# A change to a kernel

A Trainium2 kernel in raw Bass. Each change is traced through the code before it is run; then its result is given, and at the end why.

## The inputs

From the reference program:

~~~python
kernel_name = 'mk_audio_tower_d1_tok_audfeat1024_r4_892d62'
~~~

The reference program's inputs, by name, type and shape:

~~~text
x: float32 [128, 256, 8]
L0_tok_conv_w: float32 [8, 64, 16]
L0_tok_emb_w: float32 [256, 512]
L0_tok_emb_b: float32 [256]
L0_attn_Wq: float32 [256, 256]
L0_attn_bq: float32 [256]
L0_attn_Wl: float32 [256, 64]
L0_attn_bl: float32 [64]
L0_attn_Wk: float32 [64, 256]
L0_attn_bk: float32 [256]
L0_attn_Wv: float32 [64, 256]
L0_attn_bv: float32 [256]
L0_attn_Wo: float32 [256, 256]
L0_attn_bo: float32 [256]
L0_ffn_router_weight: float32 [16, 256]
L0_ffn_e_bias: float32 [16]
L0_ffn_gate_w: float32 [16, 128, 256]
L0_ffn_up_w: float32 [16, 128, 256]
L0_ffn_down_w: float32 [16, 256, 128]
L0_ffn_sh_gate_w: float32 [256, 256]
L0_ffn_sh_up_w: float32 [256, 256]
L0_ffn_sh_down_w: float32 [256, 256]
~~~

## The kernel

This version passes the check below. Parts that the changes do not touch are left out, as marked.

~~~python
from contextlib import ExitStack
import concourse.bass as bass
from concourse import mybir
F32 = mybir.dt.float32
F32R = mybir.dt.float32r
BF16 = mybir.dt.bfloat16
I32 = mybir.dt.int32
U32 = mybir.dt.uint32
ALU = mybir.AluOpType
ACT = mybir.ActivationFunctionType
AX_X = mybir.AxisListType.X
P = 128
TOK = 2048
SEQ = 16
D = 256
KD = D // P
CH = 512
NCH = TOK // CH
NT = CH // P
NTT = TOK // P
Q = 32
NQ = P // Q
NB = 2 * NQ * NT * 2
NE = 16
NSH = 2
NU = NE + NSH
NGRP, TOPG, TOPK = 4, 2, 4
EPG = NE // NGRP
SCALE = 16 ** -0.5
ROUTE_SCALE = 2.5
EPS = 1e-5
BIG = 3.4028234e38
R = TOK + P
ROW = D + NE
TILES = 80
PAIRS = TILES // 2
GRP = 16
SKIP = 1 << 20
C_BQ, C_BL, C_BK, C_BV, C_EVEN, C_ODD, NCOL = 0, 2, 3, 5, 7, 8, 9
W_Q, W_L, W_K, W_V, W_O, W_R, W_END = 0, 512, 768, 1024, 1280, 1792, 1824
XB, YB, XT = 6, 4, 3
GAP_SHARED, TAIL_SHARED = (0, 1, 2, 3), ()
ROUTE_OPS, SLOT_OPS, TAB_OPS = 20, 8, 9
STEPS = 15
LATER = 6
SCATTER_AT = STEPS - LATER
def order():
    for i in range(LATER * (NCH - 1) + STEPS):
        for c in reversed(range(NCH)):
            if 0 <= i - LATER * c < STEPS:
                yield i - LATER * c, c
def tower(nc, x_t, tok_w, attn_w, ffn_w, cols, rows, tri, ident, out_t, comb_d):
    at = {"end": (nc.sbuf_base + 63) // 64 * 64}
    def sb(name, shape, dt=F32, over=None, skip=0):
        size = 2 if dt == BF16 else 4
        for n in shape[1:]:
            size *= n
        start = at[over] + skip if over else at["end"]
        at[name] = start
        if not over:
            at["end"] += (size + 31) // 32 * 32
        assert start + size <= nc.sbuf_usable_end, (name, start, size)
        return nc.alloc_sbuf_tensor_at(name, shape, dt, offset=start)
    with ExitStack() as ctx:
        def sem(name):
            return ctx.enter_context(nc.semaphore(name))
        def pair(name):
            return sem(name + "0"), sem(name + "1")
        def psum(name, shape):
            return ctx.enter_context(nc.psum_tensor(name, shape, F32))
        xs = nc.dram_tensor("xs", (NE * R + P, ROW), F32, kind="Internal").ap()
        yr = nc.dram_tensor("yr", (TOK * TOPK, D), F32, kind="Internal").ap()
        ffn = sb("ffn", [P, NU, 3 * D])
        aw = sb("aw", [P, W_END])
        xn2t = sb("xn2t", [P, KD, TOK])
        hres = sb("hres", [P, NTT, D])
        w_tok = sb("w_tok", [P, D])
        ident_s = sb("ident_s", [P, P])
# ... lines 79 to 89 left out
        before = sb("before", [P, P], BF16)
        ones = sb("ones", [P, P], BF16)
        er1 = sb("er1", [P, NE])
        thr = sb("thr", [P, NE])
        upto = sb("upto", [P, NE, NE])
        kcol = sb("kcol", [P, 2])
        tok4 = sb("tok4", [P, NTT])
        rstd = sb("rstd", [P, 2, 6, NT])
        zero = sb("zero", [P, ROW])
        m_bf = sb("m_bf", [P, NTT, NE], BF16)
        m_sum = sb("m_sum", [P, NCH, NE], BF16)
        w_sel = sb("w_sel", [P, NTT, NE])
        wj = sb("wj", [P, NTT, TOPK])
        idx = sb("idx", [P, NTT, TOPK], U32)
        cnt = sb("cnt", [P, 3, NE])
        tab_f = sb("tab_f", [P, 4])
        tab = sb("tab", [1, 2, TILES], I32)
        zrow = sb("zrow", [1, NE], I32)
        def two(name, shape, dt=F32, over=None, skip=0):
            return [sb(f"{name}{i}", shape, dt, over and f"{over}{i}", skip) for i in range(2)]
        at["phase"] = at["end"]
# ... lines 111 to 120 left out
        p32 = two("p32", [P, NB, Q])
        xn2 = two("xn2", [P, NT, ROW])
# ... lines 123 to 130 left out
        masked = two("masked", [P, NT, NE + 8])
        top = two("top", [P, NT, 8])
        found = two("found", [P, NT, NE + 8])
        sel = two("sel", [P, NT, NE])
        slot = two("slot", [P, NT, NE])
        slots = two("slots", [P, NT, 8])
        which = two("which", [P, NT, TOPK, NE], over="p32")
        jay = two("jay", [P, NT, NE])
        emb_s = sb("emb_s", [P, 4 * (D + Q)], over="pt0")
        it = sb("it", [P, NB * SEQ], I32, over="pt1")
        grid = sb("grid", [P, NE, NE], over="which0")
        at["b"] = at["phase"]
        def after(name, shape, dt=F32):
            t = sb(name, shape, dt, over="b")
            size = 4
            for n in shape[1:]:
                size *= n
            at["b"] += (size + 31) // 32 * 32
            return t
        ps = [psum(f"ps{i}", [P, 4, 512]) for i in range(2)]
        sg_s = after("sg_s", [P, 2, CH])
        h_s = after("h_s", [P, 2, NSH, CH])
        xb = after("xb", [P, XB, 2, ROW])
        xts = after("xts", [P, XT, 2, KD, P])
        g_s = after("g_s", [P, 2, 2, P])
        hb = after("hb", [P, 2, 2, P])
        hts = after("hts", [P, 2, 2, P])
        ys = after("ys", [P, YB, 2, D])
        yidx = after("yidx", [P, YB, 2], U32)
        at["b"] = at["xb"]
        yl = after("yl", [P, NTT, TOPK, D])
        acc = after("acc", [P, 3, D])
        part = after("part", [P, 3, D])
        out_s = after("out_s", [P, 2, KD, CH])
        tok_in, small_in, aw_in, dummy_in, zero_in = (sem(x) for x in ("tok_in", "small_in", "aw_in", "dummy_in", "zero_in"))
        x_in, scat, ffn_in = pair("x_in"), pair("scat"), sem("ffn_in")
        iotas, consts, pool_consts, half_done = sem("iotas"), sem("consts"), sem("pool_consts"), sem("half_done")
        wtok_mm, wtok_done, brow_mm, brow_done = sem("wtok_mm"), sem("wtok_done"), sem("brow_mm"), sem("brow_done")
        h0_mm, h0_done, h0_bo = sem("h0_mm"), sem("h0_done"), sem("h0_bo")
# ... lines 170 to 174 left out
        p_done, p_odd, pt_done, pv_mm, ot_odd, ot_done = (sem(x) for x in ("p_done", "p_odd", "pt_done", "pv_mm", "ot_odd", "ot_done"))
        wo_mm, h1_done, lg_mm, lg_exp = (sem(x) for x in ("wo_mm", "h1_done", "lg_mm", "lg_exp"))
        route, sel_done, rank_mm, slot_step, slot_done, rows_ready = (sem(x) for x in ("route", "sel_done", "rank_mm", "slot_step", "slot_done", "rows_ready"))
        cnt_mm, tab_step, tab_tr, tab_done = (sem(x) for x in ("cnt_mm", "tab_step", "tab_tr", "tab_done"))
        sh_mm, sh_silu, sh_gated, sh_down, sh_added = (sem(x) for x in ("sh_mm", "sh_silu", "sh_gated", "sh_down", "sh_added"))
        xb_in = [sem(f"xb_in{i}") for i in range(XB)]
        y_out = [sem(f"y_out{i}") for i in range(YB)]
        tx, xt_done, gu_mm, g_done, h_done, th, ht_done, dn_mm, y_done, yidx_done = (
            sem(x) for x in ("tx", "xt_done", "gu_mm", "g_done", "h_done", "th", "ht_done", "dn_mm", "y_done", "yidx_done"))
        yl_in = [sem(f"yl_in{i}") for i in range(NTT)]
        acc_step, acc_done, part_done, acc_mm, out_act, out_dve = (sem(x) for x in ("acc_step", "acc_done", "part_done", "acc_mm", "out_act", "out_dve"))
        stored = pair("stored")
        block = ctx.enter_context(nc.Block())
        def bc(ap, n):
            return ap.unsqueeze(len(ap.shape)).to_broadcast([*ap.shape, n])
        def flat(ap):
            return ap.rearrange("p a b -> p (a b)")
        def spread(ap, n):
            return ap.unsqueeze(2).to_broadcast([ap.shape[0], ap.shape[1], n, ap.shape[2]])
        def tile_cols(t):
            return slice(t * P, t * P + P)
        def four(c):
            return slice(c * NT, c * NT + NT)
        def h_bank(p):
            return ps[p % 2][:, 3 - p % 2, 0:2 * P]
        def token_major(c, b):
            return ps[c % 2][:, b:b + 2, :].rearrange("p b (t d) -> p (b t) d", d=D)
        def columns(expert):
            w = ffn[:, :, :].rearrange("p u n -> p (u n)")
            gu = w[:, bass.ds((expert + NSH) * 3 * D, 2 * D)].rearrange("p (a k i) -> p k a i", a=2, k=KD)
            return gu, w[:, bass.ds((expert + NSH) * 3 * D + 2 * D, D)]
        shared = (*GAP_SHARED, *TAIL_SHARED)
        def of_pair(b, j0, j1):
            return b[:, :, :].rearrange("p g (x j) -> p (g x) j", j=Q)[:, :, j0:j1]
        def of_head(b, h):
            return b[:, :, :].rearrange("p r (x h i) -> p r x h i", h=2, i=Q)[:, :, :, h, :]
        def by_block(ap):
            return ap[:, :, :].rearrange("p m (t r i) -> p r (m t) i", r=NQ, i=Q)
        def load_tab(engine, r, a, b, top):
            return nc.values_load_multi_w_load_instructions(
                tab[0:1, r, a:b], engines=[engine], min_val=0, max_val=top,
                skip_runtime_bounds_check_because="the table is clamped to this range where it is made")[1]
        @block.sync
        def _(sp):
            def load_x(c):
                if c > 1:
                    sp.wait_ge(h0_mm, c - 1)
                sp.dma_start(x_s[c % 2][:, :], x_t[:, c * CH:(c + 1) * CH]).then_inc(x_in[c % 2], 16)
            sp.dma_start(emb_s[:, :], tok_w).then_inc(tok_in, 16)
            load_x(0)
            sp.dma_start(col[:, :], cols).then_inc(small_in, 16)
            sp.dma_start(row[:, :], rows).then_inc(small_in, 16)
            sp.dma_start(ident_s[:, :], ident).then_inc(small_in, 16)
            sp.dma_start(tri_s[:, :], tri).then_inc(small_in, 16)
            sp.dma_start(aw[:, :], attn_w).then_inc(aw_in, 16)
            load_x(1)
            sp.wait_ge(pool_consts, 1)
            sp.dma_start(xs[NE * R:NE * R + P, :], zero[:, :]).then_inc(dummy_in, 16)
            load_x(2)
            for u in range(NU):
                sp.dma_start(ffn[:, u, :], ffn_w[u]).then_inc(ffn_in, 16)
            load_x(3)
            sp.wait_ge(tab_done, 2)
            at_e = nc.values_load_multi_w_load_instructions(
                zrow[0:1, :], engines=[sp.engine], min_val=0, max_val=NE * R,
                skip_runtime_bounds_check_because="e * R + a count of at most TOK tokens")[1]
            for e in range(NE):
                sp.dma_start(xs[bass.ds(at_e[e], P), :], zero[:, :]).then_inc(zero_in, 16)
            for i in range(2):
                sp.wait_ge(scat[i], 16 * NT * TOPK * (NCH // 2))
            sp.wait_ge(zero_in, 16 * NE)
            sp.wait_ge(dummy_in, 16)
            sp.wait_ge(slot_step, SLOT_OPS * NCH)
            for p in range(PAIRS):
                if p % (GRP // 2) == 0:
                    base = load_tab(sp.engine, 1, 2 * p, 2 * p + GRP, NE * R)
                if p >= XB:
                    sp.wait_ge(tx, p - XB + 1)
                    sp.wait_ge(yidx_done, p - XB + 1)
                for j in range(2):
                    sp.dma_start(xb[:, p % XB, j, :], xs[bass.ds(base[2 * p % GRP + j], P), :]).then_inc(xb_in[p % XB], 16)
            for s in range(YB):
                sp.wait_ge(y_out[s], 32 * (PAIRS // YB))
            for t in range(NTT):
                sp.dma_start(yl[:, t, :, :], yr[t * P * TOPK:(t + 1) * P * TOPK, :].rearrange("(p j) d -> p j d", j=TOPK)).then_inc(yl_in[t], 16)
            for c in range(NCH):
                sp.wait_ge(out_act, c + 1)
                sp.wait_ge(out_dve, c + 1)
                sp.dma_start(out_t[:, :, c * CH:(c + 1) * CH], out_s[:, c % 2, :, :]).then_inc(stored[c % 2], 16)
            for i in range(2):
                sp.wait_ge(stored[i], 16 * NCH // 2)
        @block.tensor
        def _(pe):
# ... lines 268 to 365 left out
            def table():
                pe.wait_ge(tab_step, TAB_OPS)
                for j in range(2):
                    last = pe.transpose(ps[1][0:1, 2, 128 + j * P:128 + j * P + TILES], tab_f[0:TILES, j:j + 1], ident_s[0:TILES, 0:TILES])
                last.then_inc(tab_tr, 1)
# ... lines 371 to 409 left out
            def transpose_h(p):
                pe.wait_ge(h_done, p + 1)
                if p > 1:
                    pe.wait_ge(ht_done, p - 1)
                for j in range(2):
                    last = pe.transpose(h_bank(p)[:, j * P:(j + 1) * P], hb[:, p % 2, j, :], ident_s[:, :])
                last.then_inc(th, 1)
# ... lines 417 to 446 left out
            pe.wait_ge(tab_done, 2)
            pe.wait_ge(sh_added, len(GAP_SHARED))
            transpose_x(0)
            transpose_x(1)
# ... lines 451 to 457 left out
                    transpose_x(p + 2)
                if p:
                    down(p - 1, held[p - 1])
                transpose_h(p)
            down(PAIRS - 1, held[PAIRS - 1])
            pe.wait_ge(y_done, PAIRS)
            for t in range(NTT):
                c = t // NT
                pe.wait_ge(acc_done, t + 1)
                pe.wait_ge(part_done, t + 1)
                if c > 1:
                    pe.wait_ge(out_act, c - 1)
                    pe.wait_ge(out_dve, c - 1)
                for k in range(KD):
                    for a, src in enumerate((acc, part)):
                        last = pe.matmul(ps[1 - c % 2][:, 2 + k, tile_cols(t % NT)], src[:, t % 3, k * P:(k + 1) * P], ident_s[:, :], start=a == 0, stop=a == 1)
                last.then_inc(acc_mm, 1)
        @block.scalar
        def _(act):
            def step(s, c):
                i, n, b = c % 2, c + 1, ps[c % 2]
                cols_c = slice(c * CH, (c + 1) * CH)
                if s == 0:
                    act.wait_ge(h0_mm, n)
                    act.activation(hres[:, four(c), :], token_major(c, 0), ACT.Relu).then_inc(h0_done, 1)
                if s in (1, 10):
                    a = int(s == 10)
                    act.wait_ge(ln_nmr[a], n)
                    dst = xn2[i] if a else xn[i]
                    if a and c > 1:
                        act.wait_ge(scat[i], 16 * NT * TOPK * (c // 2))
                    for t in range(2):
                        last = act.activation(dst[:, t, 0:D], hres[:, c * NT + t, :], ACT.Identity, bias=rstd[:, i, 5, t:t + 1], scale=rstd[:, i, 2, t:t + 1])
                    last.then_inc(xn_act[a], 1)
                if s in (2, 11):
                    a = int(s == 11)
                    for k in range(KD):
                        act.wait_ge(xn_tr[a], KD * c + k + 1)
                        act.activation(xn2t[:, k, cols_c] if a else xnt[i][:, k, :], b[:, 2 * a + k, :], ACT.Copy).then_inc(xnt_done[a], 1)
                if s == 3:
                    act.wait_ge(lat_mm, n)
                    act.activation(lat[i][:, :], b[:, 2, :], ACT.Identity, bias=col[:, C_BL:C_BL + 1], scale=1.0).then_inc(lat_done, 1)
                    for m in range(KD):
                        act.wait_ge(q_mm, KD * c + m + 1)
                        act.activation(q_s[i][:, m, :], b[:, m, :], ACT.Identity, bias=bq_s[:, m:m + 1], scale=SCALE).then_inc(q_done, 1)
                if s == 4:
                    for m in range(KD):
                        act.wait_ge(k_mm, KD * c + m + 1)
                        for h in range(2):
                            last = act.activation(keo[i][:, m, h, :], b[:, 3 - m, :], ACT.Identity, bias=bk_e[:, h, m:m + 1], scale=mask[h])
                        last.then_inc(k_done, 1)
                    act.wait_ge(v_mm, n)
                    act.activation(v_s[i][:, :, :], token_major(c, 0), ACT.Copy).then_inc(v_done, 1)
                if s == 5:
                    act.wait_ge(sc_mm, n)
                    act.activation(sd[i][:, :, :], of_pair(b, 0, SEQ), ACT.Identity, bias=0.0, scale=even).then_inc(sc_even, 1)
                if s == 6:
                    act.wait_ge(sm_sub, n)
                    act.activation(sd[i][:, :, :], sd[i][:, :, :], ACT.Exp).then_inc(sm_exp, 1)
                    act.wait_ge(p_done, n)
                    act.activation(p32[i][:, :, 0:SEQ], sd[i][:, :, :], ACT.Identity, bias=0.0, scale=even)
                    act.activation(p32[i][:, :, SEQ:Q], sd[i][:, :, :], ACT.Identity, bias=0.0, scale=odd).then_inc(p_odd, 1)
                if s == 8:
                    act.wait_ge(pv_mm, n)
                    act.activation(by_block(ot[i]), of_head(b, 1), ACT.Identity, bias=0.0, scale=odd).then_inc(ot_odd, 1)
                if s == 12:
                    act.wait_ge(lg_mm, n)
                    act.activation(flat(score[i][:, :, :]), b[:, 2, 0:NT * NE], ACT.Exp, scale=-1.0).then_inc(lg_exp, 1)
            def shared_half(j):
                for u in range(NSH):
                    n = j * NSH + u
                    act.wait_ge(sh_mm, 2 * n + 1)
                    if n >= 2:
                        act.wait_ge(sh_gated, n - 1)
                    act.activation(sg_s[:, u, :], ps[0][:, 2 * u, :], ACT.Silu).then_inc(sh_silu, 1)
            def evict_x(p):
                act.wait_ge(tx, p + 1)
                if p >= XT:
                    act.wait_ge(gu_mm, p - XT + 1)
                act.activation(xts[:, p % XT, :, :, :].rearrange("p j k n -> p (j k n)"), ps[0][:, 0, :], ACT.Copy).then_inc(xt_done, 1)
            def evict_y(p):
                act.wait_ge(dn_mm, p + 1)
                if p >= YB:
                    act.wait_ge(y_out[p % YB], 32 * (p // YB))
                act.activation(ys[:, p % YB, :, :].rearrange("p j d -> p (j d)"), ps[1][:, p % 2, :], ACT.Copy).then_inc(y_done, 1)
            act.wait_ge(wtok_mm, 1)
            act.activation(w_tok[:, :], ps[0][:, 2, 0:D], ACT.Copy).then_inc(wtok_done, 1)
            act.wait_ge(small_in, 64)
            act.activation(row_h[:, :], row[0:1, 0:D], ACT.Copy).then_inc(half_done, 1)
            act.wait_ge(consts, 2)
            for s, c in order():
# ... lines 549 to 553 left out
            for p in range(PAIRS):
                act.wait_ge(gu_mm, p + 1)
                if p > 1:
                    act.wait_ge(h_done, p - 1)
                act.activation(g_s[:, p % 2, :, :], ps[0][:, 1 + p % 2, :].rearrange("p (j a i) -> p j a i", j=2, a=2)[:, :, 0, :], ACT.Silu).then_inc(g_done, 1)
                if p + 2 < PAIRS:
                    evict_x(p + 2)
                if p:
                    evict_y(p - 1)
            evict_y(PAIRS - 1)
            for t in range(NTT):
                c = t // NT
                act.wait_ge(yl_in[t], 16)
                if t > 2:
                    act.wait_ge(acc_mm, t - 2)
                act.activation(part[:, t % 3, :], yl[:, t, 3, :], ACT.Copy, scale=wj[:, t, 3:4]).then_inc(part_done, 1)
                if t % NT == NT - 1:
                    act.wait_ge(acc_mm, t + 1)
                    if c > 1:
                        act.wait_ge(stored[c % 2], 16 * (c // 2))
                    act.activation(out_s[:, c % 2, 0, :], ps[1 - c % 2][:, 2, :], ACT.Copy).then_inc(out_act, 1)
        @block.vector
        def _(dve):
            def norm_stats(a, c):
                i, n = c % 2, c + 1
                for t in range(NT):
                    last = dve.bn_stats(bn[i][:, t, :], hres[:, c * NT + t, :])
                last.then_inc(ln_bn[a], 1)
                dve.wait_ge(ln_bn[a], n)
                for t in range(NT):
                    last = dve.bn_aggr(mv[i][:, t, :], bn[i][:, t, :])
                last.then_inc(ln_mv[a], 1)
                dve.wait_ge(ln_mv[a], n)
                dve.tensor_scalar(rstd[:, i, 4, :], mv[i][:, :, 0], -1.0, None, ALU.mult).then_inc(ln_neg[a], 1)
            def step(s, c):
                i, n, b = c % 2, c + 1, ps[c % 2]
                cols_c = slice(c * CH, (c + 1) * CH)
                if s == 1:
                    dve.wait_ge(h0_done, n)
                    norm_stats(0, c)
                if s == 5:
                    dve.wait_ge(sc_even, n)
                    dve.scalar_tensor_tensor(sd[i][:, :, :], of_pair(b, SEQ, Q), odd, sd[i][:, :, :], ALU.mult, ALU.add).then_inc(sc_done, 1)
                    dve.wait_ge(sc_done, n)
                    dve.tensor_reduce(mx[i][:, :], sd[i][:, :, :], AX_X, ALU.max).then_inc(sm_max, 1)
                    dve.wait_ge(sm_max, n)
                    dve.tensor_tensor(sd[i][:, :, :], sd[i][:, :, :], bc(mx[i][:, :], SEQ), ALU.subtract).then_inc(sm_sub, 1)
                if s == 6:
                    dve.wait_ge(sm_exp, n)
                    dve.tensor_reduce(rc[i][:, 0, :], sd[i][:, :, :], AX_X, ALU.add).then_inc(sm_sum, 1)
                    dve.wait_ge(sm_sum, n)
                    dve.reciprocal(rc[i][:, 0, :], rc[i][:, 0, :]).then_inc(sm_rc, 1)
                    dve.wait_ge(sm_rc, n)
                    dve.tensor_tensor(sd[i][:, :, :], sd[i][:, :, :], bc(rc[i][:, 0, :], SEQ), ALU.mult).then_inc(p_done, 1)
                if s == 7:
                    dve.wait_ge(p_odd, n)
                    dve.transpose(flat(pt[i][:, :, :]), flat(p32[i][:, :, :])).then_inc(pt_done, 1)
                if s == 8:
                    dve.wait_ge(ot_odd, n)
                    for r in range(NQ):
                        out = by_block(ot[i])[:, r, :, :]
                        last = dve.scalar_tensor_tensor(out, of_head(b, 0)[:, r, :, :], even, out, ALU.mult, ALU.add)
                    last.then_inc(ot_done, 1)
                if s == 9:
                    dve.wait_ge(wo_mm, n)
                    dve.wait_ge(h0_bo, n)
                    dve.tensor_tensor(hres[:, four(c), :], token_major(c, 0), hres[:, four(c), :], ALU.add).then_inc(h1_done, 1)
                    dve.wait_ge(h1_done, n)
                    norm_stats(1, c)
                if s == 13:
                    routing(c)
                if s == 14:
                    slots_of(c)
            def routing(c):
                i = c % 2
                done = [ROUTE_OPS * c]
                def follow(ins):
                    done[0] += 1
                    ins.then_inc(route, 1)
                    dve.wait_ge(route, done[0])
# ... lines 634 to 667 left out
                with nc.allow_low_precision("counts of at most four"):
                    dve.tensor_reduce(m_sum[:, c, :], m_bf[:, four(c), :].rearrange("p t e -> p e t"), AX_X, ALU.add).then_inc(sel_done, 1)
                w = w_sel[:, four(c), :]
                tot = g[:, 2, :, 0]
                follow(dve.tensor_tensor(w, sel[i][:, :, :], z[:, :, :], ALU.mult))
                follow(dve.tensor_reduce(tot, w, AX_X, ALU.add))
                follow(dve.tensor_scalar(tot, tot, 1e-20, None, ALU.add))
                follow(dve.reciprocal(tot, tot))
                follow(dve.scalar_tensor_tensor(w, w, ROUTE_SCALE, bc(tot, NE), ALU.mult, ALU.mult))
                assert done[0] == ROUTE_OPS * (c + 1)
            def slots_of(c):
                i, b = c % 2, ps[c % 2]
                done = [SLOT_OPS * c]
                def follow(ins):
                    done[0] += 1
                    ins.then_inc(slot_step, 1)
                    dve.wait_ge(slot_step, done[0])
                four_of = slots[i][:, :, 0:TOPK]
                dve.wait_ge(rank_mm, c + 1)
                follow(dve.tensor_tensor(slot[i][:, :, :], b[:, 3, 0:NT * NE].rearrange("p (t e) -> p t e", t=NT), er1[:, :].unsqueeze(1).to_broadcast([P, NT, NE]), ALU.add))
                dve.sem_inc(slot_done, 1)
                follow(dve.tensor_tensor(slot[i][:, :, :], slot[i][:, :, :], sel[i][:, :, :], ALU.mult))
                for t in range(NT):
                    last = dve.max(slots[i][:, t, :], slot[i][:, t, :])
                follow(last)
                dve.tensor_scalar(idx[:, four(c), :], four_of, -1.0, None, ALU.add)
                by_expert = which[i][:, :, :, :].rearrange("p t a b -> p t (a b)").rearrange("p t (e j) -> p t e j", j=TOPK)
                follow(dve.tensor_tensor(by_expert, four_of.unsqueeze(2).to_broadcast([P, NT, NE, TOPK]), bc(slot[i][:, :, :], TOPK), ALU.is_gt))
                follow(dve.tensor_reduce(jay[i][:, :, :], by_expert, AX_X, ALU.add))
                if c > 1:
                    dve.wait_ge(scat[i], 16 * NT * TOPK * (c // 2))
                dve.tensor_tensor(xn2[i][:, :, D:ROW].bitcast(U32), jay[i][:, :, :], bc(tok4[:, four(c)], NE), ALU.add).then_inc(rows_ready, 1)
                if c == NCH - 1:
                    table(b)
                by_rank = which[i][:, :, :, :]
                follow(dve.tensor_tensor(by_rank, bc(four_of, NE), spread(slot[i][:, :, :], TOPK), ALU.is_equal))
                follow(dve.tensor_tensor(by_rank, by_rank, spread(w_sel[:, four(c), :], TOPK), ALU.mult))
                follow(dve.tensor_reduce(wj[:, four(c), :], by_rank, AX_X, ALU.add))
                assert done[0] == SLOT_OPS * (c + 1)
            def table(b):
                done = [0]
                def follow(ins):
                    done[0] += 1
                    ins.then_inc(tab_step, 1)
                    dve.wait_ge(tab_step, done[0])
                n_e, c_e, s_e = (cnt[:, j, :] for j in range(3))
                dve.wait_ge(cnt_mm, 1)
                follow(dve.tensor_copy(n_e, b[:, 2, 0:NE]))
                dve.scalar_tensor_tensor(zrow[0:1, :], cnt[0:1, 0, :], -1.0, er1[0:1, :], ALU.add, ALU.add).then_inc(tab_done, 1)
                follow(dve.tensor_tensor(grid[:, :, :], bc(n_e, NE), thr[:, :].unsqueeze(1).to_broadcast([P, NE, NE]), ALU.is_gt))
                follow(dve.tensor_reduce(c_e, grid[:, :, :], AX_X, ALU.add))
                follow(dve.tensor_tensor(grid[:, :, :], upto[:, :, :], c_e.unsqueeze(1).to_broadcast([P, NE, NE]), ALU.mult))
                follow(dve.tensor_reduce(s_e, grid[:, :, :], AX_X, ALU.add))
                past, jump = grid[:, 0, :], grid[:, 1, :]
                dve.tensor_scalar(past, s_e, kcol[:, 0:1], None, ALU.is_le)
                follow(dve.tensor_scalar(jump, c_e, -float(P), float(R), ALU.mult, ALU.add))
                follow(dve.tensor_tensor(jump, past, jump, ALU.mult))
                dve.tensor_reduce(tab_f[:, 2:3], past, AX_X, ALU.add)
                follow(dve.tensor_reduce(tab_f[:, 3:4], jump, AX_X, ALU.add))
                dve.tensor_scalar(tab_f[:, 0:1], tab_f[:, 2:3], float(NE - 1), None, ALU.min)
                follow(dve.tensor_scalar(tab_f[:, 1:2], tab_f[:, 3:4], kcol[:, 1:2], float(NE * R), ALU.add, ALU.min))
                assert done[0] == TAB_OPS
                dve.wait_ge(tab_tr, 1)
                dve.tensor_copy(tab[0:1, :, :], b[0:1, 2, P:3 * P].rearrange("p (r k) -> p r k", r=2)[:, :, 0:TILES]).then_inc(tab_done, 1)
            def shared_half(j):
                for u in range(NSH):
# ... lines 734 to 736 left out
                    if j > 1:
                        dve.wait_ge(sh_down, j - 1)
                    dve.tensor_tensor(h_s[:, j % 2, u, :], sg_s[:, u, :], ps[0][:, 2 * u + 1, :], ALU.mult).then_inc(sh_gated, 1)
            def shared_add(j):
                c = shared[j]
                dve.wait_ge(sh_down, j + 1)
                dve.tensor_tensor(hres[:, four(c), :], token_major(1, 0), hres[:, four(c), :], ALU.add).then_inc(sh_added, 1)
            def where(p, experts):
                dve.wait_ge(xb_in[p % XB], 32 * (p // XB + 1))
                if p >= YB:
                    dve.wait_ge(y_out[p % YB], 32 * (p // YB))
                for j in range(2):
                    last = dve.tensor_copy(yidx[:, p % YB, j:j + 1], xb[:, p % XB, j, :].bitcast(U32)[:, bass.ds(experts[2 * p % GRP + j] + D, 1)])
                last.then_inc(yidx_done, 1)
            def iota_consts():
                dve.wait_ge(iotas, 1)
                dve.tensor_scalar(before[:, :], it[:, 0:P], 0.0, None, ALU.is_gt)
                dve.tensor_scalar(upto[:, :, :].rearrange("p a b -> p (a b)"), it[:, P:P + NE * NE], 0.0, None, ALU.is_ge)
                for dst, at_it in ((er1, 384), (thr, 400), (tok4, 418)):
                    dve.tensor_copy(dst[:, :], it[:, at_it:at_it + NE])
                dve.tensor_copy(kcol[:, :], it[:, 416:418])
            for i in range(2):
                dve.memset(rstd[:, i, 3, :], EPS)
                dve.memset(rstd[:, i, 1, :], -0.5)
                dve.memset(masked[i][:, :, NE:NE + 8], -BIG)
# ... lines 762 to 767 left out
            dve.tensor_scalar(bk_e[:, 0, :], col[:, C_BK:C_BK + KD], even, None, ALU.mult)
            dve.tensor_scalar(bk_e[:, 1, :], col[:, C_BK:C_BK + KD], odd, None, ALU.mult).then_inc(consts, 1)
            for s, c in order():
                if s == 5 and c == 0:
# ... lines 772 to 781 left out
            for p in range(PAIRS):
                if p % (GRP // 2) == 0:
                    experts = load_tab(dve.engine, 0, 2 * p, 2 * p + GRP, NE - 1)
                dve.wait_ge(g_done, p + 1)
                if p > 1:
                    dve.wait_ge(th, p - 1)
                dve.tensor_tensor(hb[:, p % 2, :, :], g_s[:, p % 2, :, :], ps[0][:, 1 + p % 2, :].rearrange("p (j a i) -> p j a i", j=2, a=2)[:, :, 1, :],
                                  ALU.mult).then_inc(h_done, 1)
                dve.wait_ge(th, p + 1)
                if p > 1:
                    dve.wait_ge(dn_mm, p - 1)
                dve.tensor_copy(flat(hts[:, p % 2, :, :]), h_bank(p)).then_inc(ht_done, 1)
                where(p, experts)
            for t in range(0, NTT, 2):
                for j in range(TOPK - 1):
                    for x in (t, t + 1):
                        if j == 0:
                            dve.wait_ge(yl_in[x], 16)
                            if x > 2:
                                dve.wait_ge(acc_mm, x - 2)
                        else:
                            dve.wait_ge(acc_step, 4 * (t // 2) + 2 * (j - 1) + x - t + 1)
                        dve.scalar_tensor_tensor(acc[:, x % 3, :], yl[:, x, j, :], wj[:, x, j:j + 1], hres[:, x, :] if j == 0 else acc[:, x % 3, :],
                                                 ALU.mult, ALU.add).then_inc(acc_done if j == TOPK - 2 else acc_step, 1)
                if (t + 2) % NT == 0:
                    c = t // NT
                    dve.wait_ge(acc_mm, t + 2)
                    if c > 1:
                        dve.wait_ge(stored[c % 2], 16 * (c // 2))
                    dve.tensor_copy(out_s[:, c % 2, 1, :], ps[1 - c % 2][:, 3, :]).then_inc(out_dve, 1)
        @block.gpsimd
        def _(pool):
            def norm(a, c):
                i, n = c % 2, c + 1
                pool.wait_ge(ln_mv[a], n)
                pool.tensor_tensor(rstd[:, i, 0, :], mv[i][:, :, 1], rstd[:, i, 3, :], ALU.add).then_inc(ln_var[a], 1)
                pool.wait_ge(ln_var[a], n)
                pool.tensor_tensor(rstd[:, i, 2, :], rstd[:, i, 0, :], rstd[:, i, 1, :], ALU.pow).then_inc(ln_rs[a], 1)
                pool.wait_ge(ln_rs[a], n)
                pool.wait_ge(ln_neg[a], n)
                pool.tensor_tensor(rstd[:, i, 5, :], rstd[:, i, 4, :], rstd[:, i, 2, :], ALU.mult).then_inc(ln_nmr[a], 1)
                pool.wait_ge(ln_nmr[a], n)
                dst = xn2[i] if a else xn[i]
                if a and c > 1:
                    pool.wait_ge(scat[i], 16 * NT * TOPK * (c // 2))
                for t in range(2, NT):
                    last = pool.tensor_scalar(dst[:, t, 0:D], hres[:, c * NT + t, :], rstd[:, i, 2, t:t + 1], rstd[:, i, 5, t:t + 1], ALU.mult, ALU.add)
                last.then_inc(xn_pool[a], 1)
            def step(s, c):
                i, n = c % 2, c + 1
                if s in (1, 10):
                    norm(int(s == 10), c)
                if s == 3:
                    pool.wait_ge(brow_done, 1)
                    pool.wait_ge(xn_act[0], n)
                    pool.wait_ge(xn_pool[0], n)
                    pool.tensor_tensor(hres[:, four(c), :], hres[:, four(c), :], brow[:, :].unsqueeze(1).to_broadcast([P, NT, D]), ALU.add).then_inc(h0_bo, 1)
            def scatter(c, t):
                pool.wait_ge(rows_ready, c + 1)
                for j in range(TOPK):
                    pool.indirect_dma_start(xs, bass.IndirectOffsetOnAxis(ap=idx[:, c * NT + t, j:j + 1], axis=0), xn2[c % 2][:, t, :], None,
                                            bounds_check=NE * R - 1, oob_is_err=False).then_inc(scat[c % 2], 16)
            def iotas_of():
                for pattern, base, per_row, a, n in (([[1, P]], 0, -1, 0, P), ([[1, NE], [-1, NE]], 0, 0, P, NE * NE), ([[R, NE]], 1, 0, 384, NE),
                                                     ([[P, NE]], 0, 0, 400, NE), ([[0, 1]], 0, 1, 416, 1), ([[0, 1]], 0, P, 417, 1),
                                                     ([[TOPK * P, NTT]], 0, TOPK, 418, NTT)):
                    last = pool.iota(it[:, a:a + n], pattern, base=base, channel_multiplier=per_row)
                last.then_inc(iotas, 1)
            pool.memset(zero[:, 0:D], 0.0)
            pool.iota(zero[:, D:ROW].bitcast(I32), [[1, NE]], base=SKIP, channel_multiplier=NE).then_inc(pool_consts, 1)
            pool.wait_ge(consts, 1)
            for s, c in order():
                step(s, c)
                if s == 1 and c == 0:
                    iotas_of()
                if c > 0 and SCATTER_AT <= s < SCATTER_AT + NT:
                    scatter(c - 1, s - SCATTER_AT)
            for t in range(NT):
                scatter(NCH - 1, t)
            for p in range(PAIRS):
                pool.wait_ge(yidx_done, p + 1)
                pool.wait_ge(y_done, p + 1)
                for j in range(2):
                    pool.indirect_dma_start(yr, bass.IndirectOffsetOnAxis(ap=yidx[:, p % YB, j:j + 1], axis=0), ys[:, p % YB, j, :], None,
                                            bounds_check=TOK * TOPK - 1, oob_is_err=False).then_inc(y_out[p % YB], 16)
def kernel(**inputs):
    import numpy as np
    import concourse.bacc as bacc
    from concourse.bass_utils import run_bass_kernel_spmd
    g = {k: np.asarray(v) for k, v in inputs.items()}
    C, F, PER = g["L0_tok_conv_w"].shape
# ... lines 873 to 877 left out
    tok = np.concatenate([emb, conv.reshape(P, -1)], 1)
# ... lines 879 to 883 left out
    experts = []
# ... lines 885 to 893 left out
    rows = np.concatenate([g["L0_tok_emb_b"], g["L0_attn_bo"], g["L0_ffn_e_bias"]])
# ... lines 895 to 899 left out
    args = [nc.dram_tensor(n, a.shape, F32, kind="ExternalInput").ap() for n, a in arrays.items()]
    out = nc.dram_tensor("out_t", (D, TOK), F32, kind="ExternalOutput").ap()
    comb_d = nc.dram_tensor("comb_d", (NE, CH), F32, kind="Internal").ap()
# ... lines 903 to 906 left out
~~~

## The check

Each version is built for the chip and then run in the instruction-level simulator with its race detector on. The run must end, and the outputs must be finite and agree with the reference within bounds. A version can fail by a data race, a semaphore race, a deadlock, NaN or inf, wrong values, a read of memory that it has not written, or a refusal by the build. The simulator fills memory that was never written with NaN and refuses most reads of bytes that still belong to an earlier tile.

## Change 1, to the kernel above

~~~diff
--- before.py
+++ after.py
@@ -31,16 +31,16 @@
 EPS = 1e-5
 BIG = 3.4028234e38
 R = TOK + P
-ROW = D + NE
+ROW = D + 1 + NE
+NACC = 2
 TILES = 80
 PAIRS = TILES // 2
 GRP = 16
-SKIP = 1 << 20
 C_BQ, C_BL, C_BK, C_BV, C_EVEN, C_ODD, NCOL = 0, 2, 3, 5, 7, 8, 9
 W_Q, W_L, W_K, W_V, W_O, W_R, W_END = 0, 512, 768, 1024, 1280, 1792, 1824
 XB, YB, XT = 6, 4, 3
 GAP_SHARED, TAIL_SHARED = (0, 1, 2, 3), ()
-ROUTE_OPS, SLOT_OPS, TAB_OPS = 20, 8, 9
+ROUTE_OPS, SLOT_OPS, TAB_OPS = 20, 3, 9
 STEPS = 15
 LATER = 6
 SCATTER_AT = STEPS - LATER
@@ -69,7 +69,7 @@
         def psum(name, shape):
             return ctx.enter_context(nc.psum_tensor(name, shape, F32))
         xs = nc.dram_tensor("xs", (NE * R + P, ROW), F32, kind="Internal").ap()
-        yr = nc.dram_tensor("yr", (TOK * TOPK, D), F32, kind="Internal").ap()
+        ya = [nc.dram_tensor(f"ya{a}", (TOK + P, D), F32, kind="Internal").ap() for a in range(NACC)]
         ffn = sb("ffn", [P, NU, 3 * D])
         aw = sb("aw", [P, W_END])
         xn2t = sb("xn2t", [P, KD, TOK])
@@ -93,13 +93,12 @@
         thr = sb("thr", [P, NE])
         upto = sb("upto", [P, NE, NE])
         kcol = sb("kcol", [P, 2])
-        tok4 = sb("tok4", [P, NTT])
+        tok = sb("tok", [P, NTT])
         rstd = sb("rstd", [P, 2, 6, NT])
         zero = sb("zero", [P, ROW])
         m_bf = sb("m_bf", [P, NTT, NE], BF16)
         m_sum = sb("m_sum", [P, NCH, NE], BF16)
         w_sel = sb("w_sel", [P, NTT, NE])
-        wj = sb("wj", [P, NTT, TOPK])
         idx = sb("idx", [P, NTT, TOPK], U32)
         cnt = sb("cnt", [P, 3, NE])
         tab_f = sb("tab_f", [P, 4])
@@ -134,11 +133,9 @@
         sel = two("sel", [P, NT, NE])
         slot = two("slot", [P, NT, NE])
         slots = two("slots", [P, NT, 8])
-        which = two("which", [P, NT, TOPK, NE], over="p32")
-        jay = two("jay", [P, NT, NE])
         emb_s = sb("emb_s", [P, 4 * (D + Q)], over="pt0")
         it = sb("it", [P, NB * SEQ], I32, over="pt1")
-        grid = sb("grid", [P, NE, NE], over="which0")
+        grid = sb("grid", [P, NE, NE], over="p320")
         at["b"] = at["phase"]
         def after(name, shape, dt=F32):
             t = sb(name, shape, dt, over="b")
@@ -156,11 +153,9 @@
         hb = after("hb", [P, 2, 2, P])
         hts = after("hts", [P, 2, 2, P])
         ys = after("ys", [P, YB, 2, D])
-        yidx = after("yidx", [P, YB, 2], U32)
+        yw = after("yw", [P, YB, 2])
         at["b"] = at["xb"]
-        yl = after("yl", [P, NTT, TOPK, D])
-        acc = after("acc", [P, 3, D])
-        part = after("part", [P, 3, D])
+        yl = after("yl", [P, NTT, NACC, D])
         out_s = after("out_s", [P, 2, KD, CH])
         tok_in, small_in, aw_in, dummy_in, zero_in = (sem(x) for x in ("tok_in", "small_in", "aw_in", "dummy_in", "zero_in"))
         x_in, scat, ffn_in = pair("x_in"), pair("scat"), sem("ffn_in")
@@ -178,11 +173,12 @@
         cnt_mm, tab_step, tab_tr, tab_done = (sem(x) for x in ("cnt_mm", "tab_step", "tab_tr", "tab_done"))
         sh_mm, sh_silu, sh_gated, sh_down, sh_added = (sem(x) for x in ("sh_mm", "sh_silu", "sh_gated", "sh_down", "sh_added"))
         xb_in = [sem(f"xb_in{i}") for i in range(XB)]
-        y_out = [sem(f"y_out{i}") for i in range(YB)]
-        tx, xt_done, gu_mm, g_done, h_done, th, ht_done, dn_mm, y_done, yidx_done = (
-            sem(x) for x in ("tx", "xt_done", "gu_mm", "g_done", "h_done", "th", "ht_done", "dn_mm", "y_done", "yidx_done"))
-        yl_in = [sem(f"yl_in{i}") for i in range(NTT)]
-        acc_step, acc_done, part_done, acc_mm, out_act, out_dve = (sem(x) for x in ("acc_step", "acc_done", "part_done", "acc_mm", "out_act", "out_dve"))
+        y_out = [pair(f"y_out{i}_") for i in range(YB)]
+        tx, xt_done, gu_mm, g_done, h_done, th, ht_done, dn_mm, y_done, yw_done = (
+            sem(x) for x in ("tx", "xt_done", "gu_mm", "g_done", "h_done", "th", "ht_done", "dn_mm", "y_done", "yw_done"))
+        yl_in = [sem(f"yl_in{i}") for i in range(NCH)]
+        ya_set = sem("ya_set")
+        acc_mm, out_act, out_dve = (sem(x) for x in ("acc_mm", "out_act", "out_dve"))
         stored = pair("stored")
         block = ctx.enter_context(nc.Block())
         def bc(ap, n):
@@ -203,6 +199,8 @@
             w = ffn[:, :, :].rearrange("p u n -> p (u n)")
             gu = w[:, bass.ds((expert + NSH) * 3 * D, 2 * D)].rearrange("p (a k i) -> p k a i", a=2, k=KD)
             return gu, w[:, bass.ds((expert + NSH) * 3 * D + 2 * D, D)]
+        def by_tile(rows, t, n):
+            return rows[t * P:(t + n) * P, :].rearrange("(t p) d -> p t d", p=P)
         shared = (*GAP_SHARED, *TAIL_SHARED)
         def of_pair(b, j0, j1):
             return b[:, :, :].rearrange("p g (x j) -> p (g x) j", j=Q)[:, :, j0:j1]
@@ -230,6 +228,8 @@
             load_x(1)
             sp.wait_ge(pool_consts, 1)
             sp.dma_start(xs[NE * R:NE * R + P, :], zero[:, :]).then_inc(dummy_in, 16)
+            for a in range(1, NACC):
+                sp.dma_start(by_tile(ya[a], 0, NTT), zero[:, 0:D].unsqueeze(1).to_broadcast([P, NTT, D])).then_inc(ya_set, 16)
             load_x(2)
             for u in range(NU):
                 sp.dma_start(ffn[:, u, :], ffn_w[u]).then_inc(ffn_in, 16)
@@ -250,13 +250,19 @@
                     base = load_tab(sp.engine, 1, 2 * p, 2 * p + GRP, NE * R)
                 if p >= XB:
                     sp.wait_ge(tx, p - XB + 1)
-                    sp.wait_ge(yidx_done, p - XB + 1)
+                    for j in range(2):
+                        sp.wait_ge(y_out[(p - XB) % YB][j], 16 * ((p - XB) // YB + 1))
                 for j in range(2):
                     sp.dma_start(xb[:, p % XB, j, :], xs[bass.ds(base[2 * p % GRP + j], P), :]).then_inc(xb_in[p % XB], 16)
+                if 0 < p <= len(shared):
+                    sp.wait_ge(sh_added, p)
+                    sp.dma_start(by_tile(ya[0], shared[p - 1] * NT, NT), hres[:, four(shared[p - 1]), :]).then_inc(ya_set, 16)
             for s in range(YB):
-                sp.wait_ge(y_out[s], 32 * (PAIRS // YB))
-            for t in range(NTT):
-                sp.dma_start(yl[:, t, :, :], yr[t * P * TOPK:(t + 1) * P * TOPK, :].rearrange("(p j) d -> p j d", j=TOPK)).then_inc(yl_in[t], 16)
+                for j in range(2):
+                    sp.wait_ge(y_out[s][j], 16 * (PAIRS // YB))
+            for c in range(NCH):
+                for a in range(NACC):
+                    sp.dma_start(yl[:, four(c), a, :], by_tile(ya[a], c * NT, NT)).then_inc(yl_in[c], 16)
             for c in range(NCH):
                 sp.wait_ge(out_act, c + 1)
                 sp.wait_ge(out_dve, c + 1)
@@ -461,17 +467,17 @@
                 transpose_h(p)
             down(PAIRS - 1, held[PAIRS - 1])
             pe.wait_ge(y_done, PAIRS)
-            for t in range(NTT):
-                c = t // NT
-                pe.wait_ge(acc_done, t + 1)
-                pe.wait_ge(part_done, t + 1)
+            for c in range(NCH):
+                pe.wait_ge(yl_in[c], 16 * NACC)
                 if c > 1:
                     pe.wait_ge(out_act, c - 1)
                     pe.wait_ge(out_dve, c - 1)
                 for k in range(KD):
-                    for a, src in enumerate((acc, part)):
-                        last = pe.matmul(ps[1 - c % 2][:, 2 + k, tile_cols(t % NT)], src[:, t % 3, k * P:(k + 1) * P], ident_s[:, :], start=a == 0, stop=a == 1)
-                last.then_inc(acc_mm, 1)
+                    for t in range(NT):
+                        for a in range(NACC):
+                            last = pe.matmul(ps[1 - c % 2][:, 2 + k, tile_cols(t)], yl[:, c * NT + t, a, k * P:(k + 1) * P], ident_s[:, :],
+                                             start=a == 0, stop=a == NACC - 1)
+                    last.then_inc(acc_mm, 1)
         @block.scalar
         def _(act):
             def step(s, c):
@@ -538,8 +544,12 @@
             def evict_y(p):
                 act.wait_ge(dn_mm, p + 1)
                 if p >= YB:
-                    act.wait_ge(y_out[p % YB], 32 * (p // YB))
-                act.activation(ys[:, p % YB, :, :].rearrange("p j d -> p (j d)"), ps[1][:, p % 2, :], ACT.Copy).then_inc(y_done, 1)
+                    for j in range(2):
+                        act.wait_ge(y_out[p % YB][j], 16 * (p // YB))
+                act.wait_ge(yw_done, p + 1)
+                for j in range(2):
+                    last = act.activation(ys[:, p % YB, j, :], ps[1][:, p % 2, j * D:(j + 1) * D], ACT.Copy, scale=yw[:, p % YB, j:j + 1])
+                last.then_inc(y_done, 1)
             act.wait_ge(wtok_mm, 1)
             act.activation(w_tok[:, :], ps[0][:, 2, 0:D], ACT.Copy).then_inc(wtok_done, 1)
             act.wait_ge(small_in, 64)
@@ -561,17 +571,11 @@
                 if p:
                     evict_y(p - 1)
             evict_y(PAIRS - 1)
-            for t in range(NTT):
-                c = t // NT
-                act.wait_ge(yl_in[t], 16)
-                if t > 2:
-                    act.wait_ge(acc_mm, t - 2)
-                act.activation(part[:, t % 3, :], yl[:, t, 3, :], ACT.Copy, scale=wj[:, t, 3:4]).then_inc(part_done, 1)
-                if t % NT == NT - 1:
-                    act.wait_ge(acc_mm, t + 1)
-                    if c > 1:
-                        act.wait_ge(stored[c % 2], 16 * (c // 2))
-                    act.activation(out_s[:, c % 2, 0, :], ps[1 - c % 2][:, 2, :], ACT.Copy).then_inc(out_act, 1)
+            for c in range(NCH):
+                act.wait_ge(acc_mm, KD * c + 1)
+                if c > 1:
+                    act.wait_ge(stored[c % 2], 16 * (c // 2))
+                act.activation(out_s[:, c % 2, 0, :], ps[1 - c % 2][:, 2, :], ACT.Copy).then_inc(out_act, 1)
         @block.vector
         def _(dve):
             def norm_stats(a, c):
@@ -673,7 +677,10 @@
                 follow(dve.tensor_reduce(tot, w, AX_X, ALU.add))
                 follow(dve.tensor_scalar(tot, tot, 1e-20, None, ALU.add))
                 follow(dve.reciprocal(tot, tot))
-                follow(dve.scalar_tensor_tensor(w, w, ROUTE_SCALE, bc(tot, NE), ALU.mult, ALU.mult))
+                if c > 1:
+                    dve.wait_ge(scat[i], 16 * NT * TOPK * (c // 2))
+                dve.tensor_copy(xn2[i][:, :, D:D + 1].bitcast(U32), tok[:, four(c)].unsqueeze(2))
+                follow(dve.scalar_tensor_tensor(xn2[i][:, :, D + 1:ROW], w, ROUTE_SCALE, bc(tot, NE), ALU.mult, ALU.mult))
                 assert done[0] == ROUTE_OPS * (c + 1)
             def slots_of(c):
                 i, b = c % 2, ps[c % 2]
@@ -690,19 +697,9 @@
                 for t in range(NT):
                     last = dve.max(slots[i][:, t, :], slot[i][:, t, :])
                 follow(last)
-                dve.tensor_scalar(idx[:, four(c), :], four_of, -1.0, None, ALU.add)
-                by_expert = which[i][:, :, :, :].rearrange("p t a b -> p t (a b)").rearrange("p t (e j) -> p t e j", j=TOPK)
-                follow(dve.tensor_tensor(by_expert, four_of.unsqueeze(2).to_broadcast([P, NT, NE, TOPK]), bc(slot[i][:, :, :], TOPK), ALU.is_gt))
-                follow(dve.tensor_reduce(jay[i][:, :, :], by_expert, AX_X, ALU.add))
-                if c > 1:
-                    dve.wait_ge(scat[i], 16 * NT * TOPK * (c // 2))
-                dve.tensor_tensor(xn2[i][:, :, D:ROW].bitcast(U32), jay[i][:, :, :], bc(tok4[:, four(c)], NE), ALU.add).then_inc(rows_ready, 1)
+                dve.tensor_scalar(idx[:, four(c), :], four_of, -1.0, None, ALU.add).then_inc(rows_ready, 1)
                 if c == NCH - 1:
                     table(b)
-                by_rank = which[i][:, :, :, :]
-                follow(dve.tensor_tensor(by_rank, bc(four_of, NE), spread(slot[i][:, :, :], TOPK), ALU.is_equal))
-                follow(dve.tensor_tensor(by_rank, by_rank, spread(w_sel[:, four(c), :], TOPK), ALU.mult))
-                follow(dve.tensor_reduce(wj[:, four(c), :], by_rank, AX_X, ALU.add))
                 assert done[0] == SLOT_OPS * (c + 1)
             def table(b):
                 done = [0]
@@ -741,18 +738,18 @@
                 c = shared[j]
                 dve.wait_ge(sh_down, j + 1)
                 dve.tensor_tensor(hres[:, four(c), :], token_major(1, 0), hres[:, four(c), :], ALU.add).then_inc(sh_added, 1)
-            def where(p, experts):
+            def weight_of(p, experts):
                 dve.wait_ge(xb_in[p % XB], 32 * (p // XB + 1))
                 if p >= YB:
-                    dve.wait_ge(y_out[p % YB], 32 * (p // YB))
-                for j in range(2):
-                    last = dve.tensor_copy(yidx[:, p % YB, j:j + 1], xb[:, p % XB, j, :].bitcast(U32)[:, bass.ds(experts[2 * p % GRP + j] + D, 1)])
-                last.then_inc(yidx_done, 1)
+                    dve.wait_ge(y_done, p - YB + 1)
+                for j in range(2):
+                    last = dve.tensor_copy(yw[:, p % YB, j:j + 1], xb[:, p % XB, j, bass.ds(experts[2 * p % GRP + j] + D + 1, 1)])
+                last.then_inc(yw_done, 1)
             def iota_consts():
                 dve.wait_ge(iotas, 1)
                 dve.tensor_scalar(before[:, :], it[:, 0:P], 0.0, None, ALU.is_gt)
                 dve.tensor_scalar(upto[:, :, :].rearrange("p a b -> p (a b)"), it[:, P:P + NE * NE], 0.0, None, ALU.is_ge)
-                for dst, at_it in ((er1, 384), (thr, 400), (tok4, 418)):
+                for dst, at_it in ((er1, 384), (thr, 400), (tok, 418)):
                     dve.tensor_copy(dst[:, :], it[:, at_it:at_it + NE])
                 dve.tensor_copy(kcol[:, :], it[:, 416:418])
             for i in range(2):
@@ -791,24 +788,12 @@
                 if p > 1:
                     dve.wait_ge(dn_mm, p - 1)
                 dve.tensor_copy(flat(hts[:, p % 2, :, :]), h_bank(p)).then_inc(ht_done, 1)
-                where(p, experts)
-            for t in range(0, NTT, 2):
-                for j in range(TOPK - 1):
-                    for x in (t, t + 1):
-                        if j == 0:
-                            dve.wait_ge(yl_in[x], 16)
-                            if x > 2:
-                                dve.wait_ge(acc_mm, x - 2)
-                        else:
-                            dve.wait_ge(acc_step, 4 * (t // 2) + 2 * (j - 1) + x - t + 1)
-                        dve.scalar_tensor_tensor(acc[:, x % 3, :], yl[:, x, j, :], wj[:, x, j:j + 1], hres[:, x, :] if j == 0 else acc[:, x % 3, :],
-                                                 ALU.mult, ALU.add).then_inc(acc_done if j == TOPK - 2 else acc_step, 1)
-                if (t + 2) % NT == 0:
-                    c = t // NT
-                    dve.wait_ge(acc_mm, t + 2)
-                    if c > 1:
-                        dve.wait_ge(stored[c % 2], 16 * (c // 2))
-                    dve.tensor_copy(out_s[:, c % 2, 1, :], ps[1 - c % 2][:, 3, :]).then_inc(out_dve, 1)
+                weight_of(p, experts)
+            for c in range(NCH):
+                dve.wait_ge(acc_mm, KD * (c + 1))
+                if c > 1:
+                    dve.wait_ge(stored[c % 2], 16 * (c // 2))
+                dve.tensor_copy(out_s[:, c % 2, 1, :], ps[1 - c % 2][:, 3, :]).then_inc(out_dve, 1)
         @block.gpsimd
         def _(pool):
             def norm(a, c):
@@ -844,11 +829,11 @@
             def iotas_of():
                 for pattern, base, per_row, a, n in (([[1, P]], 0, -1, 0, P), ([[1, NE], [-1, NE]], 0, 0, P, NE * NE), ([[R, NE]], 1, 0, 384, NE),
                                                      ([[P, NE]], 0, 0, 400, NE), ([[0, 1]], 0, 1, 416, 1), ([[0, 1]], 0, P, 417, 1),
-                                                     ([[TOPK * P, NTT]], 0, TOPK, 418, NTT)):
+                                                     ([[P, NTT]], 0, 1, 418, NTT)):
                     last = pool.iota(it[:, a:a + n], pattern, base=base, channel_multiplier=per_row)
                 last.then_inc(iotas, 1)
-            pool.memset(zero[:, 0:D], 0.0)
-            pool.iota(zero[:, D:ROW].bitcast(I32), [[1, NE]], base=SKIP, channel_multiplier=NE).then_inc(pool_consts, 1)
+            pool.memset(zero[:, :], 0.0)
+            pool.iota(zero[:, D:D + 1].bitcast(I32), [[0, 1]], base=TOK, channel_multiplier=1).then_inc(pool_consts, 1)
             pool.wait_ge(consts, 1)
             for s, c in order():
                 step(s, c)
@@ -858,12 +843,14 @@
                     scatter(c - 1, s - SCATTER_AT)
             for t in range(NT):
                 scatter(NCH - 1, t)
+            pool.wait_ge(ya_set, 16 * (NACC - 1 + NCH))
             for p in range(PAIRS):
-                pool.wait_ge(yidx_done, p + 1)
                 pool.wait_ge(y_done, p + 1)
                 for j in range(2):
-                    pool.indirect_dma_start(yr, bass.IndirectOffsetOnAxis(ap=yidx[:, p % YB, j:j + 1], axis=0), ys[:, p % YB, j, :], None,
-                                            bounds_check=TOK * TOPK - 1, oob_is_err=False).then_inc(y_out[p % YB], 16)
+                    if p:
+                        pool.wait_ge(y_out[(p - 1) % YB][j], 16 * ((p - 1) // YB + 1))
+                    pool.indirect_dma_start(ya[j], bass.IndirectOffsetOnAxis(ap=xb[:, p % XB, j, D:D + 1].bitcast(U32), axis=0), ys[:, p % YB, j, :], None,
+                                            bounds_check=TOK + P - 1, oob_is_err=True, compute_op=ALU.add).then_inc(y_out[p % YB][j], 16)
 def kernel(**inputs):
     import numpy as np
     import concourse.bacc as bacc
~~~

### Trace

**1. Inventory, in diff order.**
- Constants: `ROW` 272→273, `NACC = 2`, `SKIP` gone, `SLOT_OPS` 8→3.
- DRAM: `yr` becomes `ya0`, `ya1` of (2176, 256).
- SBUF: `tok4`→`tok`; `wj`, `which`, `jay`, `yidx`, `acc`, `part` go; `grid` overlays `p320`; `yw` is new; `yl` becomes [P,16,2,256].
- Semaphores: `y_out` in pairs, `yw_done`, `yl_in` per chunk, `ya_set`; `acc_step`, `acc_done`, `part_done` go.
- SP: zero `ya1`, wait on `y_out` before xb reuse, store `hres` to `ya0`, load `yl`.
- PE: the final sum runs over `yl`; `acc_mm` counts per k.
- ACT: `evict_y` scales by `yw`; tail per chunk.
- DVE: routing writes token and weights into `xn2`; `weight_of`; tail copies.
- Pool: token iota, full memset of `zero` plus an iota column, accumulating DMAs into `ya[j]`.

**2. Do the operation counts match?** `slots_of` now calls `follow` for the add, the multiply and the max: 3, so the assert holds, and SP's `slot_step` wait is 12. Routing replaces its last followed operation one for one, so 20 stands. The unfollowed `idx` operation still reads phase-A `slots`, but `rows_ready` comes from it, the scatters wait for that, and SP waits on `scat` before any xb load. xb cannot land on `slots` early.

**3. xn2 columns.** D holds the token and D+1..272 the 16 weights. For c=2, `wait_ge(scat[i], 16 * NT * TOPK * (c // 2))` is 256, met by chunk 0's 16 DMAs, which Pool issues during chunk 1's steps 9..12, before chunk 2's routing. Columns 0:D are written by ACT and Pool, which are disjoint. `tok` is iota `[[P, NTT]]` with multiplier 1: 128t+p, at most 2047, exact in fp32. This agrees with `by_tile`'s "(t p)". `rows_ready` comes later on DVE, after waited operations. Closed.

**4. Space and overlays.** Growth is tens of bytes against removals, so no sum is needed. `grid` keeps its old place at the start of `p320`, since `which0` overlaid `p320`. `yl` is 32768 bytes from xb's start, then `out_s` 8192. xb+xts take 26208+6144=32352, so these cover g_s, hb, hts and part of ys. SP loads `yl` after both `y_out[s][j]` reach 160, which implies all 40 pairs' evictions and their feeding reads. Closed.

**5. Pair loop, first trips.** Pool p=0 waits `y_done` 1; `evict_y(0)` waits `yw_done` 1; DVE's `weight_of(0)` waits `xb_in[0]` 32. So the index column in xb has landed before Pool uses it. `yw` reuse at p=4 waits `y_done` 1, the eviction that read slot 0. `ys` reuse at p=4 waits `y_out[0][j]` 16.

**6. xb reuse, middle and last.** At p=6 SP waits `y_out[0][j]` ≥ 16; at p=39, pair 33, slot 1, ≥ 144. Could it deadlock? Pair p-6 needs x loads only to about p-4 through `transpose_x(p + 2)`, already issued. SP's `sh_added` waits at p=1..4 are met without any xb. DVE's wait on `y_done` p-3 is satisfied by ACT work on earlier pairs. No cycle shows in printed lines; `transpose_x` and `down` are partly left out.

**7. Accumulation order.** An accumulate reads its destination and writes later, and the Trainium skill's DMA page says another access landing between is lost unless the semaphore is waited on. Before `ya[j]` at p, Pool waits `y_out[(p - 1) % YB][j]` ≥ 16*((p-1)//4+1): p=1 gives 16, p=39 gives slot 2, 160, pair 38's total. The j values use separate tensors. Within one DMA, tokens of one expert are distinct and padding rows carry distinct TOK+p. `ya_set` must be 80: one zeroing plus four stores, the full total. Add on the Pool queue is the legal kind. Bound 2175 covers the largest index 2048+127.

**8. Final sum.** For each t the two matmuls with start then stop run back to back, so clearing the bank's bits by the next t harms no open group. ACT reads bank 2 at `acc_mm` 2c+1 while PE writes bank 3; DVE reads bank 3 at 2c+2. c=2 reuses ps[1] after `out_act` 1 and `out_dve` 1. `yl_in[c]` is 32 from two DMAs. Closed.

**9. Pool memset and iota.** `pool.memset(zero[:, :], 0.0)` now covers column D, which the next iota rewrites with no wait. Each core handles the same 16 partitions in both and starts the second after its share of the first, per the skill's GPSIMD page. No cross-core overlap arises. How the race detector treats write-after-write on one engine is not printed, so a small doubt stays.

**10. Who writes `ya` before its first read?** `ya[1]` is set by `by_tile(ya[a], 0, NTT)`: rows 0..2047. `ya[0]` is set by four stores of 512 rows: 0..2047. Both tensors have TOK + P = 2176 rows. Rows 2048..2175 have no writer.

Do the accumulates reach them? `zero[:, D:D + 1]` is TOK+p, and those rows fill xs after each expert's count and at the dummy base. At 8192 assignments over 16 experts, 80 tiles hold 10240 rows, so 2048 rows are padding and dummy rows in every run. Their index points to 2048..2175, and `compute_op=ALU.add` reads the destination. The old code's `SKIP` indices were out of bounds and dropped; the new ones are in bounds. The added value is weight 0 times a finite result, so NaN + 0 = NaN is stored.

**11. Does that NaN reach the output?** `yl` loads only rows below 2048, so `out_t` stays clean. The fault is an unwritten DRAM read that leaves NaN on the way, at the first padding row processed.

**12. Weighing.** Ordering, counts and overlays close. The certain event is the accumulate into the unset rows 2048..2175, on any schedule; the same-engine overlap in `zero` is only possible. The forecast is that NaN in those rows stops the run; should the simulator let an accumulate into unread rows go by, the version would pass.

Verdict before the run: it produces NaN or inf (chance of passing: 42 in 100).

### Result

The version failed with a data race.

~~~text
RaceCondition: Single-core race (core 0)
WRITE(zero_72) without proper synchronization with prior op WRITE(zero_72) which is Pool instruction #5, but this WRITE is only synchronized with Pool instructions through #4.
Prior Instruction I-7486 :  PL Memset out=[dt.float32@zero_72_set:[[273, 128], [1, 273]]] mode=Const constant=0 
Current Instruction I-7487 :  PL Iota out=[dt.int32@zero_72_set+256:[[273, 128], [1, 1]]] pattern=[[0, 1]] base=2048 channel_multiplier=1  update:S[pool_consts]++1
~~~

## Trying a fix

Step 9 found it: I-7487, the iota of column D (`zero_72_set+256`), rewrites what Pool instruction #5, memset I-7486 over 273 columns, wrote; synchronization reaches only #4. Disjoint writes cure it. Step 10's unset rows 2048..2175 must also be zeroed and counted in `ya_set`.

~~~diff
--- before.py
+++ after.py
@@ -229,4 +229,6 @@
             sp.wait_ge(pool_consts, 1)
             sp.dma_start(xs[NE * R:NE * R + P, :], zero[:, :]).then_inc(dummy_in, 16)
+            for a in range(NACC):
+                sp.dma_start(ya[a][TOK:TOK + P, :], zero[:, 0:D]).then_inc(ya_set, 16)
             for a in range(1, NACC):
                 sp.dma_start(by_tile(ya[a], 0, NTT), zero[:, 0:D].unsqueeze(1).to_broadcast([P, NTT, D])).then_inc(ya_set, 16)
@@ -833,5 +835,6 @@
                     last = pool.iota(it[:, a:a + n], pattern, base=base, channel_multiplier=per_row)
                 last.then_inc(iotas, 1)
-            pool.memset(zero[:, :], 0.0)
+            pool.memset(zero[:, 0:D], 0.0)
+            pool.memset(zero[:, D + 1:ROW], 0.0)
             pool.iota(zero[:, D:D + 1].bitcast(I32), [[0, 1]], base=TOK, channel_multiplier=1).then_inc(pool_consts, 1)
             pool.wait_ge(consts, 1)
@@ -844,5 +847,5 @@
             for t in range(NT):
                 scatter(NCH - 1, t)
-            pool.wait_ge(ya_set, 16 * (NACC - 1 + NCH))
+            pool.wait_ge(ya_set, 16 * (2 * NACC - 1 + NCH))
             for p in range(PAIRS):
                 pool.wait_ge(y_done, p + 1)
~~~

The memsets cover columns 0:256 and 257:273 and the iota covers 256, so no two writes overlap, and `pool_consts` still follows all three. `ya_set` now receives seven increments of 16, matching the wait for 112, and every row that an accumulate reads is set. No space is added. The remaining risk is a second fault behind the early stop, likely in an overlay or in the left-out lines. Chance of passing: 77 in 100.

The patched version passed the check.

The run confirms that no write to `zero` overlaps another and that the longer `ya_set` total balances; it was not run on a chip. The race is cured at the cost of one more memset. "must also be zeroed" is not proven: `yl` loads only rows below 2048. The two stores end the unset reads of step 10, but `pool` now waits for two more stores.

## Why change 1 failed

The deciding rule comes from the message: two overlapping writes on one Pool queue need synchronisation, issue order not being enough. In the passing kernel before the change, `zero[:, 0:D]` and `zero[:, D:ROW]` were disjoint, and that protected the same two lines.

On a chip the harm is unclear. Both operands start at the same partition, so each core meets its own earlier write and starts the iota after its share of the memset. Chip behaviour: not run.

The trace in hindsight. Step 9 found the pair but said "No cross-core overlap arises", judging by cores where the check judges by synchronised overlap, and left "a small doubt". Step 12 then ranked it "only possible". The printed code showed the habit: `norm` waits on `ln_var` and `ln_rs` between dependent Pool instructions, and the old `zero` writes were disjoint. The diff alone widened one into the other.

Steps 10 to 12 rightly saw accumulates into rows 2048 to 2175 of `ya` that no line of the failing version initialises, but the forecast that their NaN stops the run was not what happened: the race was reported. The patched version zeroes those rows, so its pass does not show what the check would do with them unset.

Step 4 miscounts: `xb` is 6\*2\*273\*4 = 13104 bytes, not 26208, or 13120 once rounded up to 32. With `xts` 6144 and `g_s`, `hb`, `hts` at 2048 each, `ys` starts at 25408, so `yl` covers 7360 bytes of it and `out_s` the other 832 and `yw`: all of `ys`, not the part that step 4 states. Its conclusion about the overlay still stands. Step 6 is one pair short: `evict_x(p + 2)` comes before `evict_y(p - 1)`, so the eviction of pair p-6 follows the load of pair p-3, not only of p-4. SP issues that load before it waits at p, so the order there still closes.

To carry over. When a change widens one of two neighbouring Pool writes to a buffer that start at the same partition, recheck that their byte ranges stay disjoint or that a semaphore wait or an explicit drain stands between them, since this check does not accept issue order for an overlap.
